# A change to a kernel

A Trainium2 kernel in raw Bass. Each change is traced through the code before it is run; then its result is given, and at the end why.

## The inputs

The reference program's inputs, by name, type and shape:

~~~text
L0_attn_x: float32 [16, 256, 128]
L0_attn_w_q: float32 [128, 128]
L0_attn_w_k: float32 [128, 32]
L0_attn_w_v: float32 [128, 32]
L0_attn_w_o: float32 [128, 128]
L0_ffn_ln1_g: float32 [128]
L0_ffn_ln1_b: float32 [128]
L0_ffn_ln2_g: float32 [128]
L0_ffn_ln2_b: float32 [128]
L0_ffn_wq: float32 [128, 128]
L0_ffn_bq: float32 [128]
L0_ffn_wk: float32 [128, 128]
L0_ffn_bk: float32 [128]
L0_ffn_wv: float32 [128, 128]
L0_ffn_bv: float32 [128]
L0_ffn_wo: float32 [128, 128]
L0_ffn_bo: float32 [128]
L0_ffn_gate_w: float32 [128, 8]
L0_ffn_gate_b: float32 [8]
L0_ffn_w1: float32 [8, 128, 512]
L0_ffn_b1: float32 [8, 512]
L0_ffn_w2: float32 [8, 512, 128]
L0_ffn_b2: float32 [8, 128]
~~~

## The kernel

This version passes the check below. Parts that the changes do not touch are left out, as marked.

~~~python
from contextlib import ExitStack
import numpy as np
import concourse.bass as bass
from concourse import mybir
ALU = mybir.AluOpType
ACT = mybir.ActivationFunctionType
F32 = mybir.dt.float32
F16 = mybir.dt.float16
BF16 = mybir.dt.bfloat16
I32 = mybir.dt.int32
X = mybir.AxisListType.X
P = 128
B, S, D = 16, 256, 128
NH, NKV, HD = 16, 4, 8
G = NH // 4
T = S // P
# ... lines 17 to 19 left out
EPS = 1e-5
ISQ = 1.0 / np.sqrt(np.float32(HD))
MS = 64.0
HQ = T * NH
HK = T * NKV
HA = HQ + HK
HT = NH + NKV
TOK = B * S
REGION = TOK + P
SLOTS = TOK // P + E - 1
IDLE = SLOTS - TOK // P
ROWS = E * REGION + IDLE * P
# ... lines 32 to 38 stand in the diff
    cos, sin = np.cos(at).astype(np.float32), np.sin(at).astype(np.float32)
    cos = np.concatenate([cos, cos], 1).reshape(T, P, HD)
    sin = np.concatenate([-sin, sin], 1).reshape(T, P, HD)
    def spread(a):
        return np.broadcast_to(a.transpose(1, 0, 2)[:, :, None, :], (P, T, HT, HD)).reshape(P, -1)
    p = np.arange(P)[:, None]
    e = np.arange(E)
    rows = lambda a: np.broadcast_to(np.asarray(a, np.float32).reshape(1, -1), (P, np.size(a)))
    small = dict(
        revexp=rows(np.tile(E - e, 2)),
        base=rows(e * REGION),
        ids=(np.arange(2)[:, None] * S + np.arange(T)[None, :] * P).reshape(1, -1) + p - 2 * S,
        part=p,
        steps=rows(np.tile(np.arange(TOK // P) * P, (E, 1))),
        ends=rows(np.tile(np.arange(TOK // P) * P + P - 1, (E, 1))),
        upto=rows(e[None, :] <= e[:, None]),
# ... lines 55 to 60 stand in the diff
    return dict(
        c_rope=np.ascontiguousarray(np.concatenate([spread(cos), spread(sin)], 1), np.float32),
# ... lines 63 to 67 left out
        self.sem, self.names = sem, names.split()
    def upto(self, n, name):
        return n * len(self.names) + self.names.index(name) + 1
class PlanSteps:
    def __init__(self, sem, names, after):
        self.sem = sem
        self.names = [names.split() + after.split() for _ in PLANS[:-1]] + [names.split()]
    def upto(self, k, name):
        return sum(len(names) for names in self.names[:k]) + self.names[k].index(name) + 1
def wait(eng, steps, n, name):
    if n >= 0:
        eng.wait_ge(steps.sem, steps.upto(n, name))
def wait_turn(eng, sem, n, buffers, each):
    eng.wait_ge(sem, (n // buffers + 1) * each)
RINGS = {'s': 2, 'p': 2}
RING_OF = dict(a="p", b="s", d_mx="s", d="p", e="s", p="p", g="p")
PLANS = [(7, 0, 9), (11, 9, 17), (14, 17, 23), (15, 23, SLOTS)]
# ... lines 85 to 92 left out
ORDER = {
    "a_load": (0, 180, 160, 3120, 3100, 7360, 10240, 13500, 16700, 19500, 22940, 25580, 28980, 31980, 36580, 39280),
    "w_fill": (20, 40, 60, 80, 100, 120, 220, 240, 280, 300, 320, 340, 360, 380, 520, 540, 560, 580, 600, 620, 720,
# ... lines 96 to 138 left out
        57360, 57460, 57480, 57500, 57520, 57540, 57560, 57740, 57760, 57780, 57800, 57820, 57840, 58180, 58200,
        58220, 58340, 58360, 58380, 58620, 59020, 59800, 59840, 59940, 60080, 61300, 61740, 61760, 61780, 61800,
# ... lines 141 to 158 stand in the diff
        46340),
    "b_sc1": (1000, 1880, 4520, 8380, 11620, 14820, 16600, 19320, 22680, 26780, 30480, 33660, 37720, 39820, 42660,
# ... lines 161 to 416 left out
    "q_pad3": (53104,),
    "q_pad4": (53105,),
# ... lines 419 to 424 stand in the diff
        return LATE[name]
    return RING_OF.get(name[:4]) or RING_OF[name[0]]
def plan_of(s):
    return next(k for k, (_, lo, hi) in enumerate(PLANS) if lo <= s < hi)
def batch_order():
    steps = [(rank, name, n) for name, ranks in ORDER.items()
             for n, rank in zip(ONLY.get(name, range(len(ranks))), ranks)]
    return [(name, n) for _, name, n in sorted(steps)]
def post_ln_block(nc, x, w_q, w_k, w_v, w_o, ln1_g, ln1_b, ln2_g, ln2_b, wq, bq, wk, bk, wv, bv, wo, bo,
                  gate_w, gate_b, w1, b1, w2, b2, c_rope, c_square, c_small, out):
    with ExitStack() as ctx:
        def sb(name, shape, dt=F32):
            return ctx.enter_context(nc.sbuf_tensor(name, shape, dt))
# ... lines 438 to 441 left out
        def steps(name, names):
            return Steps(sem(name), names)
# ... lines 444 to 449 left out
        identh = sb("identh", [P, P], F16)
        blank = sb("blank", [P, 512], F16)
        rope = sb("rope", [P, 2, HA * HD])
        small = sb("small", [P, sum(NCONST.values())])
# ... lines 454 to 456 left out
        w_out2 = sb("w_out2", [P, D])
# ... lines 458 to 463 stand in the diff
        w_down = sb("w_down", [P, E * FF])
# ... lines 465 to 470 left out
        xT = sb("xT", [P, S])
# ... lines 472 to 484 stand in the diff
        p1 = sb("p1", [P, 6, 1024])
        sums1 = sb("sums1", [P, 512])
        rec1 = sb("rec1", [P, T * NH])
        o1 = sb("o1", [P, T, D])
        oT1 = sb("oT1", [P, S])
        r1 = sb("r1", [P, 2, T, D])
        st1 = sb("st1", [P, T, 6])
        mv1 = sb("mv1", [P, 2, T, 2])
        ve1 = sb("ve1", [P, 2, T])
        rl1 = sb("rl1", [P, 2, 2, T])
        x1 = sb("x1", [P, 4, T, D])
        x1b = sb("x1b", [P, 4, T, D])
        xh2 = sb("xh2", [P, T, D])
        hnT = sb("hnT", [P, S])
        qk2 = sb("qk2", [P, 2 * HQ * HD])
        stack2 = sb("stack2", [P, 2 * HQ, 32], F16)
        qs2 = sb("qs2", [P, 2, G, S], F16)
# ... lines 502 to 505 left out
        mT2 = sb("mT2", [NH, 2, S], F16)
# ... lines 507 to 513 left out
        mv3 = sb("mv3", [P, T, 2])
        ve3 = sb("ve3", [P, T])
# ... lines 516 to 518 left out
        lg = sb("lg", [P, T, E])
        top = sb("top", [P, T])
        eq = sb("eq", [P, T, E])
        rev = sb("rev", [P, T, E])
        top2 = sb("top2", [P, T])
        hot = sb("hot", [P, T, E])
        rb = sb("rb", [P, T, 2, E])
        place = sb("place", [P, T, E])
        posf = sb("posf", [P, T])
        pos = sb("pos", [P, 2, T], I32)
        fr = sb("fr", [P, E + 1])
        fdiff = sb("fdiff", [P, E])
        given = sb("given", [P, E + 1])
# ... lines 532 to 560 left out
        const = {}
        for k, n in NCONST.items():
            const[k] = small[:, o:o + n]
            o += n
        eye, before, ones = (ident[:, j * P:(j + 1) * P] for j in range(3))
        qkv1_in, consts_in, weights_in, experts_in = sem("qkv1_in"), sem("consts_in"), sem("weights_in"), sem("experts_in")
        idle_rows = sem("idle_rows")
# ... lines 568 to 609 stand in the diff
        pads_out = sem("pads_out")
# ... lines 611 to 651 left out
        READER = dict(a_xT=(a_s, "xT"), a_qkv=(a_v, "in"), a_qT=(a_wq, "qT"), a_kT=(a_wk, "kT"), d_xT=(d_s, "xT"),
# ... lines 653 to 660 left out
        for j, (name, n) in enumerate(order):
            if name == "w_fill":
                user = next((step for step in order[j:] if step[0] in READER and ring_of(*step) == "p"), None)
# ... lines 664 to 674 left out
        def bank(name, n):
            k = ring_of(name, n)
            return ring[k][turn[name, n] % RINGS[k]]
# ... lines 678 to 688 left out
        def _(sp):
# ... lines 690 to 692 left out
            def a_load(n):
                if n == 4:
                    for dst, src in EXPERTS:
                        sp.dma_start(dst, src).then_inc(experts_in, 16)
                if n == 5:
                    sp.wait_ge(s_v.sem, s_v.upto(0, "padcol"))
                    for j in range(IDLE):
                        sp.dma_start(routed[E * REGION + j * P:E * REGION + (j + 1) * P, :], padrow[:, :]
                                     ).then_inc(idle_rows, 16)
                wait(sp, c_v, n - 4, "res")
                if n > 0:
# ... lines 704 to 712 stand in the diff
                    load_x(0)
            for dst, src in BIASES:
                sp.dma_start(dst, src).then_inc(weights_in, 16)
            def g_row(s):
                k = plan_of(s)
                sp.wait_ge(r_v.sem, r_v.upto(k, "row"))
                for n in (PLANS[k][0] - 1, PLANS[k][0]):
                    wait_turn(sp, rows_out[n % 2], n, 2, 16 * T)
# ... lines 721 to 725 left out
                at = sp.value_load(slots[0:1, 1, s:s + 1], min_val=0, max_val=ROWS - P)
# ... lines 727 to 732 left out
            def q_pad(n, e):
                sp.wait_ge(pad_v.sem, pad_v.upto(0, "rows"))
                at = sp.value_load(padpos[0:1, e:e + 1], min_val=0, max_val=E * REGION - PADS * P)
# ... lines 736 to 738 left out
            parts = dict(a_load=a_load, d_m=d_m, g_row=g_row, g_w=g_w)
            numbered(parts, "q_pad", E, q_pad)
            pipeline(parts)
            for q in range(4):
                sp.wait_ge(y_out[q], 16 * len(range(q, SLOTS, 4)))
            sp.wait_ge(pads_out, 16 * E)
            sp.wait_ge(idle_rows, 16 * IDLE)
        @block.tensor
        def _(pe):
            pe.wait_ge(qkv1_in, 16 * len(QKV1))
            def claim(name, n):
                k = ring_of(name, n)
                before = turn[name, n] - RINGS[k]
# ... lines 752 to 757 stand in the diff
                shape, user, at = fillers[k]
                claim(user, at)
                spare = bank(user, at)
# ... lines 761 to 766 left out
            def a_xT(n):
# ... lines 768 to 771 left out
                mm.then_inc(a_t.sem, 1)
            def a_qkv(n):
                pe.wait_ge(a_s.sem, a_s.upto(n, "xT"))
                claim("a_qkv", n)
                for t in range(T):
                    mm = nc.tensor.matmul(bank("a_qkv", n)[:, t * 256:t * 256 + 192], xT[:, t * P:(t + 1) * P], w_qkv1[:],
# ... lines 778 to 784 stand in the diff
                    for t in range(T):
                        h = t * HT + 4 * g
                        mm = nc.tensor.transpose(bankh("a_qT", n)[:, g * S + t * P:g * S + t * P + P],
                                                 stack1[:, h:h + 4, :].rearrange("p h e -> p (h e)"), identh[:])
                mm.then_inc(a_u.sem, 1)
            def a_kT(n):
# ... lines 791 to 793 left out
                    mm = nc.tensor.transpose(bankh("a_kT", n)[:, t * P:t * P + P],
                                             stack1[:, h:h + 4, :].rearrange("p h e -> p (h e)"), identh[:])
                mm.then_inc(a_u.sem, 1)
            def b_sc(n, u):
# ... lines 798 to 802 left out
                for j in range(2):
                    i = 2 * (u // 3) + j
                    if k < 2:
                        keys, rows = 0, qs1[32 * i:32 * i + 32, n % 2, 2 * k:2 * k + 2, :].rearrange("p g s -> p (g s)")
                    else:
                        keys, rows = 1, qs1[32 * i:32 * i + 32, n % 2, :, P:S]
# ... lines 809 to 812 left out
            def c_pv(n, k):
                half, v = k // 2, k % 2
# ... lines 815 to 845 left out
                pe.wait_ge(c_s.sem, c_s.upto(n, "sum"))
# ... lines 847 to 855 left out
            def d_xT(n):
                pe.wait_ge(c_v.sem, c_v.upto(n, "xh"))
                claim("d_xT", n)
                for t in range(T):
                    mm = nc.tensor.transpose(bank("d_xT", n)[:, t * P:(t + 1) * P], xh2[:, t, :], eye)
# ... lines 861 to 866 left out
            def turn_stack(first, preph):
                for g in range(G):
                    for t in range(T):
                        h = first + t * NH + 4 * g
                        mm = nc.tensor.transpose(preph[:, g * S + t * P:g * S + t * P + P],
# ... lines 872 to 878 stand in the diff
                claim("d_kT", n)
                turn_stack(HQ, bankh("d_kT", n))
# ... lines 881 to 893 left out
            def d_mT(n):
                pe.wait_ge(m_v.sem, m_v.upto(n, "nm"))
                claim("d_mT", n)
                for t in range(T):
                    mm = nc.tensor.transpose(bank("d_mT", n)[0:NH, t * P:(t + 1) * P], nm2[:, t, :], eye)
# ... lines 899 to 905 stand in the diff
                    for j in range(2):
                        i, g = 2 * (u // 2 % 2) + j, 2 * half + v
                        mm = nc.tensor.matmul(bank(f"e_sc{u}", n)[:, j * 512 + v * S:j * 512 + (v + 1) * S],
                                              kc2[32 * i:32 * i + 32, n % 2, g, keys * P:(keys + 1) * P],
                                              qs2[32 * i:32 * i + 32, n % 2, g, :], start=True, stop=True)
                mm.then_inc(e_t.sem, 1)
            def f_pv(n, k):
                half, v = k // 2, k % 2
                if v == 0:
                    pe.wait_ge(e_s.sem, e_s.upto(n, f"exp{4 * half + 3}"))
                if k == 0:
                    wait(pe, f_v, n - 1, "rb1")
                for keys in range(T):
                    for c in range(4):
                        u, at = 4 * half + 2 * (c % 2) + keys, v * 512 + c // 2 * S
# ... lines 921 to 925 left out
                pe.wait_ge(f_s.sem, f_s.upto(n, "sum"))
# ... lines 927 to 934 left out
                pe.wait_ge(f_v.sem, f_v.upto(n, "xh"))
# ... lines 936 to 945 left out
                pe.wait_ge(f_v.sem, f_v.upto(n, "hot"))
# ... lines 947 to 979 left out
            parts = dict(a_xT=a_xT, a_qkv=a_qkv, a_qT=a_qT, a_kT=a_kT, c_ob=c_ob, c_oT=c_oT, c_y=c_y, d_xT=d_xT,
# ... lines 981 to 990 left out
        def _(act):
            for dst, src in CONSTS:
                act.dma_start(dst, src).then_inc(consts_in, 16)
            for dst, src in WEIGHTS:
                act.dma_start(dst, src).then_inc(weights_in, 16)
# ... lines 996 to 1001 stand in the diff
                nc.scalar.activation(p1[:, u], bank(f"b_sc{u}", n)[:], ACT.Tanh, scale=float(ISQ / CAP)).then_inc(b_s.sem, 1)
            def b_exp(n, u):
                act.wait_ge(b_s.sem, b_s.upto(n, f"tanh{u}"))
                nc.scalar.activation(p1[:, u], p1[:, u], ACT.Exp, scale=CAP).then_inc(b_x.sem, 1)
            def c_sum(n):
                act.wait_ge(c_t.sem, c_t.upto(n, "pv3"))
                wait(act, c_t, n - 1, "ob")
                nc.scalar.copy(sums1[:], out1[:]).then_inc(c_s.sem, 1)
            def c_oTc(n):
                act.wait_ge(c_t.sem, c_t.upto(n, "oT"))
                nc.scalar.copy(oT1[:], out1[:, 0:S]).then_inc(c_s.sem, 1)
# ... lines 1013 to 1025 stand in the diff
                wait(act, f_t, n - 1, f"pv{u // 4 * 2 + 1}")
                nc.scalar.activation(p2[:, u], bank(f"e_sc{u}", n)[:], ACT.Exp, scale=float(ISQ)).then_inc(e_s.sem, 1)
            def f_sum(n):
                act.wait_ge(f_t.sem, f_t.upto(n, "pv3"))
                wait(act, f_t, n - 1, "ob")
                nc.scalar.copy(sums2[:], out2[:]).then_inc(f_s.sem, 1)
            def f_oTc(n):
                act.wait_ge(f_t.sem, f_t.upto(n, "oT"))
                nc.scalar.copy(oT2[:], out2[:, 0:S]).then_inc(f_s.sem, 1)
# ... lines 1035 to 1041 left out
            def g_hTc(s):
                act.wait_ge(hT_t.sem, hT_t.upto(s, "x"))
                wait(act, up_t, s - 2, "x")
                nc.scalar.activation(t_hT[:, s % 2, :], bank("g_hT", s)[:, 0:P], ACT.Identity, scale=ln_cols[:, 2:3],
                                     bias=ln_cols[:, 3:4]).then_inc(hT_s.sem, 1)
            def g_mid(s):
# ... lines 1048 to 1051 left out
                wait(act, down_t, s - 2, "x")
                for c in range(FC):
                    last = nc.scalar.activation(t_midT[:, s % 2, c * P:(c + 1) * P],
# ... lines 1055 to 1061 stand in the diff
            numbered(parts, "e_exp", 8, e_exp)
            pipeline(parts)
        @block.vector
        def _(dve):
            dve.wait_ge(qkv1_in, 16 * len(QKV1))
            nc.vector.tensor_copy(identh[:], eye).then_inc(s_v.sem, 1)
            dve.wait_ge(consts_in, 16 * len(CONSTS))
            nc.vector.tensor_copy(rb[:, 1, 1, :], const["base"]).then_inc(s_v.sem, 1)
            nc.vector.memset(row[:, :, :, D * 2 + 1:], 0.0).then_inc(s_v.sem, 1)
            nc.vector.tensor_copy(row[:, :, :, 2 * D:2 * D + 1],
                                  const["ids"].rearrange("p (b t a) -> p b t a", b=2, a=1)).then_inc(s_v.sem, 1)
            nc.vector.memset(padrow[:], 0.0).then_inc(s_v.sem, 1)
            dve.wait_ge(s_v.sem, s_v.upto(0, "pad"))
            nc.vector.memset(padrow[:, 2 * D:2 * D + 1], float(TOK)).then_inc(s_v.sem, 1)
# ... lines 1076 to 1081 stand in the diff
            def a_rope(n):
                dve.wait_ge(a_t.sem, a_t.upto(n, "qkv"))
                wait(dve, c_t, n - 2, "pv3")
                got = bank("a_qkv", n)[:].rearrange("p (t e) -> p t e", t=T)
                nc.vector.tensor_copy(
                    v1[:, n % 2].rearrange("p t i v (z y) -> p t i (v z) y", y=16)[:, :, :, 0::3, 0:HD],
                    got[:, :, D + 32:D + 64].rearrange("p t (i a e) -> p t i a e", i=NKV, a=1).broadcast_to([P, T, NKV, 2, HD]))
                nc.vector.tensor_tensor(rot1[:], got[:, :, 0:HT * HD], cosines, ALU.mult)
                q4 = got[:, :, 0:HT * HD].rearrange("p t (h a e) -> p t h a e", a=2, e=HD // 2)
                s4 = sw1[:].rearrange("p t (h a e) -> p t h a e", a=2, e=HD // 2)
# ... lines 1092 to 1112 stand in the diff
                                        ).then_inc(root_v.sem, 1)
                y, known = guess1[:, 1].bitcast(F32), "guess"
                for k in range(3):
# ... lines 1116 to 1122 stand in the diff
                        nc.vector.scalar_tensor_tensor(turns1[:, k], root1[:, 1], 1.5, y, ALU.add, ALU.mult
                                                       ).then_inc(root_v.sem, 1)
                        y, known = turns1[:, k], f"y{k}"
                    else:
                        nc.vector.scalar_tensor_tensor(rs1[:], root1[:, 1], 1.5, y, ALU.add, ALU.mult
# ... lines 1128 to 1133 stand in the diff
                dve.wait_ge(a_v.sem, a_v.upto(n, "qn"))
                wait(dve, a_u, n - 1, "kT")
                nc.vector.tensor_copy(stack1[:, :, 0:HD], qn1[:]).then_inc(a_v.sem, 1)
# ... lines 1137 to 1142 stand in the diff
                nc.vector.tensor_copy(qs1[:, n % 2].rearrange("p g s -> p (g s)"), bankh("a_qT", n)).then_inc(a_wq.sem, 1)
            def a_kTc(n):
                dve.wait_ge(a_u.sem, a_u.upto(n, "kT"))
                wait(dve, b_t, n - 2, "sc5")
                nc.vector.tensor_copy(kT1[:, n % 2, :], bankh("a_kT", n)[:, 0:S]).then_inc(a_wk.sem, 1)
            def d_qTc(n):
                dve.wait_ge(d_u.sem, d_u.upto(n, "qT"))
                wait(dve, e_t, n - 2, "sc7")
                nc.vector.tensor_copy(qs2[:, n % 2].rearrange("p g s -> p (g s)"), bankh("d_qT", n)).then_inc(d_wq.sem, 1)
# ... lines 1152 to 1159 left out
                dve.wait_ge(st.sem, st.upto(n, "rec"))
# ... lines 1161 to 1163 left out
            def c_o(n):
                dve.wait_ge(c_t.sem, c_t.upto(n, "ob"))
                normalise(out1, rec1, o1, n, c_v)
            def moments(r, st_, mv, n, steps_):
# ... lines 1168 to 1170 left out
                dve.wait_ge(steps_.sem, steps_.upto(n, "st"))
# ... lines 1172 to 1174 left out
            def c_r(n):
                dve.wait_ge(c_t.sem, c_t.upto(n, "y"))
                wait(dve, c_p, n - 2, "x1")
                nc.vector.tensor_tensor(r1[:, n % 2], out1[:, 0:T * D].rearrange("p (t d) -> p t d", t=T), xs[:, n % 4],
                                        ALU.add).then_inc(c_v.sem, 1)
# ... lines 1180 to 1189 stand in the diff
                                                   ALU.subtract, ALU.mult)
                return last
            def c_xh(n):
                dve.wait_ge(c_p.sem, c_p.upto(n, "rstd"))
                wait(dve, d_t, n - 1, "xT")
                norm(lambda t: xh2[:, t, :], r1[:, n % 2], mv1[:, n % 2], rl1[:, n % 2, 1]).then_inc(c_v.sem, 1)
            def d_b(n, t):
                dve.wait_ge(d_t.sem, d_t.upto(n, f"qkv{t}"))
                if t == 0:
                    wait(dve, f_t, n - 2, "pv3")
# ... lines 1200 to 1204 left out
                nc.vector.tensor_tensor(
                    halves(v2[:, n % 2, t]), bank(f"d_qkv{t}", n)[:, 2 * D:3 * D].rearrange("p (c v e) -> p c v e", c=8, v=2),
                    b_qkv2[:, 2 * D:3 * D].rearrange("p (c v e) -> p c v e", c=8, v=2), ALU.add).then_inc(d_v.sem, 1)
            def d_hi(n):
                dve.wait_ge(d_v.sem, d_v.upto(n, "qkv1"))
                wait(dve, d_u, n - 1, "kT")
                q3 = qk2[:].rearrange("p (h e) -> p h e", e=HD)
                nc.vector.tensor_copy(stack2[:, :, 0:HD], q3).then_inc(d_v.sem, 1)
            def d_lo(n):
                dve.wait_ge(d_v.sem, d_v.upto(n, "hi"))
                q3 = qk2[:].rearrange("p (h e) -> p h e", e=HD)
                nc.vector.tensor_tensor(stack2[:, 0:HQ, 2 * HD:3 * HD], q3[:, 0:HQ], stack2[:, 0:HQ, 0:HD],
# ... lines 1217 to 1222 stand in the diff
                    wait(dve, m_v, n - 1, "nm")
                t, pair, k = j // 4, j // 2 % 2, j % 2
                nc.vector.tensor_reduce(mx2[:, t, 2 * pair:2 * pair + 2, 2 * k:2 * k + 2],
                                        bank(f"d_mx{j}", n)[:].rearrange("p (z g s) -> p z g s", z=2, g=2),
                                        X, ALU.max).then_inc(m_v.sem, 1)
            def d_nm(n):
                dve.wait_ge(m_v.sem, m_v.upto(n, "max7"))
                wait(dve, n_t, n - 1, "mT")
# ... lines 1231 to 1236 left out
            def f_r(n):
                dve.wait_ge(f_t.sem, f_t.upto(n, "y"))
                dve.wait_ge(c_p.sem, c_p.upto(n, "x1b"))
                wait(dve, f_p, n - 2, "sum")
                nc.vector.tensor_tensor(r2[:, n % 2], out2[:, 0:T * D].rearrange("p (t d) -> p t d", t=T), x1b[:, n % 4],
                                        ALU.add).then_inc(f_v.sem, 1)
# ... lines 1243 to 1250 stand in the diff
                    wait_turn(dve, rows_out[n % 2], n - 2, 2, 16 * T)
                norm(lambda t: row[:, n % 2, t, 0:D], r2[:, n % 2], mv3, rl3).then_inc(f_v.sem, 1)
            def f_pick(n):
# ... lines 1254 to 1256 left out
                nc.vector.tensor_tensor(lg[:], out2[:, 0:T * E].rearrange("p (t e) -> p t e", t=T), b_gate[:],
                                        ALU.add).then_inc(f_v.sem, 1)
                dve.wait_ge(f_v.sem, f_v.upto(n, "lg"))
                nc.vector.tensor_reduce(top[:], lg[:], X, ALU.max).then_inc(f_v.sem, 1)
                dve.wait_ge(f_v.sem, f_v.upto(n, "top"))
                nc.vector.tensor_tensor(eq[:], lg[:], spread(top), ALU.is_ge).then_inc(f_v.sem, 1)
                dve.wait_ge(f_v.sem, f_v.upto(n, "eq"))
                nc.vector.tensor_tensor(rev[:], eq[:], const["revexp"].rearrange("p (t e) -> p t e", t=T),
                                        ALU.mult).then_inc(f_v.sem, 1)
                dve.wait_ge(f_v.sem, f_v.upto(n, "rev"))
                nc.vector.tensor_reduce(top2[:], rev[:], X, ALU.max).then_inc(f_v.sem, 1)
                dve.wait_ge(f_v.sem, f_v.upto(n, "top2"))
# ... lines 1269 to 1273 left out
                        dve.wait_ge(f_v.sem, f_v.upto(n, "rb0"))
# ... lines 1275 to 1278 left out
                dve.wait_ge(f_v.sem, f_v.upto(n, "rb1"))
                nc.vector.tensor_tensor(place[:], rb[:, :, 0, :], hot[:], ALU.mult).then_inc(f_v.sem, 1)
                dve.wait_ge(f_v.sem, f_v.upto(n, "place"))
                nc.vector.tensor_reduce(posf[:], place[:], X, ALU.add).then_inc(f_v.sem, 1)
                dve.wait_ge(f_v.sem, f_v.upto(n, "posf"))
# ... lines 1284 to 1290 left out
            def p_plan(n):
                k = [last for last, *_ in PLANS].index(n)
                last, lo, hi = PLANS[k]
                c, final = hi - lo, k == LAST
                if k == 0:
                    dve.wait_ge(s_v.sem, s_v.upto(0, "given"))
                dve.wait_ge(f_v.sem, f_v.upto(n, "rb1"))
                rows = rb[:, 1, 1, :]
# ... lines 1299 to 1309 left out
                nc.vector.tensor_tensor(below[:], const["upto"].rearrange("p (e k) -> p e k", e=E),
                                        under(ntile[:], E), ALU.mult).then_inc(r_v.sem, 1)
# ... lines 1312 to 1331 left out
                nc.vector.tensor_tensor(slots[:, 1, lo:hi], slotf[:, 0:c], const["slotrow"][:, 0:c], ALU.add
                                        ).then_inc(r_v.sem, 1)
# ... lines 1334 to 1345 left out
                dve.wait_ge(parts_v.sem, parts_v.upto(0, "top"))
# ... lines 1347 to 1360 left out
            def g_z(s):
# ... lines 1362 to 1367 left out
                dve.wait_ge(z_v.sem, z_v.upto(s, "st"))
                nc.vector.bn_aggr(t_mv[:, h, :], t_st[:, h, :]).then_inc(z_v.sem, 1)
                dve.wait_ge(z_v.sem, z_v.upto(s, "mv"))
                nc.vector.tensor_scalar(t_ve[:, h, :], t_mv[:, h, 1:2], EPS, None, ALU.add).then_inc(z_v.sem, 1)
# ... lines 1372 to 1374 left out
            def g_y(s):
                h = s % 2
# ... lines 1377 to 1383 stand in the diff
            numbered(parts, "d_max", 8, d_max)
            pipeline(parts)
        @block.gpsimd
        def _(pool):
# ... lines 1388 to 1390 left out
            nc.gpsimd.memset(stack2[:, :, 3 * HD:], 0.0).then_inc(s_p.sem, 1)
# ... lines 1392 to 1397 left out
                                 1.0).then_inc(s_p.sem, 1)
            nc.gpsimd.memset(stack2[:, HQ:, 3 * HD:3 * HD + 1], MS).then_inc(s_p.sem, 1)
# ... lines 1400 to 1417 stand in the diff
                    w = p1[:, u].rearrange("p (i s) -> p i s", i=4)[:, :, 0:P]
                else:
                    w = p1[:, u].rearrange("p (i s) -> p i s", i=8)
# ... lines 1421 to 1427 stand in the diff
                if n == 0:
                    pool.wait_ge(weights_in, WEIGHTS_IN)
                pool.wait_ge(c_p.sem, c_p.upto(n, "rstd"))
                wait(pool, f_v, n - 4, "x2")
                wait(pool, f_p, n - 4, "sum")
                for t in range(T):
                    last = nc.gpsimd.tensor_scalar(x1[:, n % 4, t, :], r1[:, n % 2, t, :], mv1[:, n % 2, t, 0:1],
                                                   rl1[:, n % 2, 0, t:t + 1], ALU.subtract, ALU.mult)
                last.then_inc(c_p.sem, 1)
                pool.wait_ge(c_p.sem, c_p.upto(n, "x1"))
# ... lines 1438 to 1449 stand in the diff
                if n >= 2:
                    wait_turn(pool, rows_out[n % 2], n - 2, 2, 16 * T)
                nc.gpsimd.tensor_tensor(row[:, n % 2, :, D:2 * D], x1[:, n % 4], r2[:, n % 2], ALU.add).then_inc(f_p.sem, 1)
                if n == 0:
                    pool.wait_ge(s_v.sem, s_v.upto(0, "padcol"))
                nc.gpsimd.tensor_scalar(row[:, n % 2, :, 2 * D], row[:, n % 2, :, 2 * D], float(2 * S), None, ALU.add
                                        ).then_inc(f_p.sem, 1)
# ... lines 1457 to 1459 left out
                pool.wait_ge(f_v.sem, f_v.upto(n, "pos"))
                pool.wait_ge(f_p.sem, f_p.upto(n, "id"))
# ... lines 1462 to 1465 left out
            def g_rs(s):
                pool.wait_ge(z_v.sem, z_v.upto(s, "ve"))
                nc.gpsimd.tensor_tensor(t_rs[:, s % 2, :], t_ve[:, s % 2, :], half[:, 0:1], ALU.pow
                                        ).then_inc(rstd_p.sem, 1)
            def g_out(s):
                pool.wait_ge(y_v.sem, y_v.upto(s, "y"))
                pool.indirect_dma_start(
# ... lines 1473 to 1479 stand in the diff
_INS = ["L0_attn_x", "L0_attn_w_q", "L0_attn_w_k", "L0_attn_w_v", "L0_attn_w_o", "L0_ffn_ln1_g", "L0_ffn_ln1_b",
# ... lines 1481 to 1496 left out
~~~

## The check

Each version is built for the chip and then run in the instruction-level simulator with its race detector on. The run must end, and the outputs must be finite and agree with the reference within bounds. A version can fail by a data race, a semaphore race, a deadlock, NaN or inf, wrong values, a read of memory that it has not written, or a refusal by the build. The simulator fills memory that was never written with NaN and refuses most reads of bytes that still belong to an earlier tile.

## Change 1, to the kernel above

~~~diff
--- before.py
+++ after.py
@@ -32,7 +32,7 @@
 ROW = 264
 PADS = 5
 NCONST = dict(revexp=2 * E, base=E, ids=4, part=1, steps=E * (TOK // P), ends=E * (TOK // P), upto=E * E, slot=SLOTS * E,
-              slotrow=SLOTS, half=HA)
+              slotrow=SLOTS, half=HA, more=2 * T)
 def constants():
     inv = 1.0 / np.float32(10000.0) ** (np.arange(0, HD, 2, dtype=np.float32) / np.float32(HD))
     at = np.arange(S, dtype=np.float32)[:, None] * inv[None, :].astype(np.float32)
@@ -55,6 +55,7 @@
         slot=rows(np.repeat(np.arange(SLOTS), E)),
         slotrow=rows(np.arange(SLOTS) * P),
         half=rows(np.full(HA, -0.5)),
+        more=rows([EPS] * T + [EPS * EPS / (1.0 + EPS)] * T),
     )
     small = np.concatenate([np.asarray(small[k], np.float32).reshape(P, n) for k, n in NCONST.items()], 1)
     q = np.arange(P)
@@ -141,18 +142,23 @@
         62460, 62480, 62500, 62520, 62540, 62560),
     "a_xT": (140, 400, 1240, 3820, 4480, 9780, 10940, 15000, 17880, 20960, 23780, 27940, 31160, 34980, 37460, 40780),
     "a_xTc": (200, 480, 1320, 3900, 4560, 9920, 12600, 15500, 18280, 21340, 24320, 27960, 31360, 35160, 37500, 40860),
-    "a_qkv": (260, 640, 2040, 4200, 6960, 10700, 13800, 16920, 19820, 23200, 26300, 29840, 33400, 37060, 40300, 42580),
-    "a_rope": (420, 680, 2100, 4260, 7120, 10840, 14120, 17260, 19920, 23380, 26520, 29900, 33780, 37220, 40360, 42720),
-    "a_sum": (440, 700, 2620, 4620, 7440, 10980, 14140, 17400, 20480, 23500, 27060, 30300, 33980, 37240, 40560, 42760),
+    "a_qkv": (260, 640, 2040, 4200, 6960, 10700, 13800, 16920, 19820, 23200, 26300, 29840, 33400, 37060, 40300,
+        42580),
+    "a_rope": (420, 680, 2100, 4260, 7120, 10840, 14120, 17260, 19920, 23380, 26520, 29900, 33780, 37220, 40360,
+        42720),
     "a_root": (460, 1020),
     "a_split": (500, 1060, 3400, 6280, 8160, 12080, 15100, 18080, 21480, 25040, 27860, 31700, 35560, 38240, 41600,
         44280),
     "a_stack": (660, 1260, 3940, 6460, 8180, 12340, 15180, 18420, 21600, 25600, 28280, 32320, 35980, 38480, 41700,
         44420),
-    "a_qT": (840, 1440, 4040, 6760, 8440, 12680, 15400, 18740, 22000, 25860, 28900, 32740, 36340, 38820, 42140, 44900),
-    "a_kT": (880, 1760, 4180, 7340, 8800, 13320, 16120, 18860, 22300, 26340, 29760, 33180, 36480, 38940, 42380, 44940),
-    "a_qTc": (900, 1800, 4100, 6800, 8520, 12840, 15580, 19120, 22240, 25960, 29260, 32780, 36460, 38860, 42220, 45100),
-    "a_kTc": (920, 1820, 4220, 7480, 9300, 13340, 16240, 18980, 22500, 26480, 29800, 33320, 36600, 39220, 42440, 45120),
+    "a_qT": (840, 1440, 4040, 6760, 8440, 12680, 15400, 18740, 22000, 25860, 28900, 32740, 36340, 38820, 42140,
+        44900),
+    "a_kT": (880, 1760, 4180, 7340, 8800, 13320, 16120, 18860, 22300, 26340, 29760, 33180, 36480, 38940, 42380,
+        44940),
+    "a_qTc": (900, 1800, 4100, 6800, 8520, 12840, 15580, 19120, 22240, 25960, 29260, 32780, 36460, 38860, 42220,
+        45100),
+    "a_kTc": (920, 1820, 4220, 7480, 9300, 13340, 16240, 18980, 22500, 26480, 29800, 33320, 36600, 39220, 42440,
+        45120),
     "b_sc0": (940, 1860, 4500, 7860, 11020, 14200, 16440, 19280, 22580, 26560, 30160, 33380, 37540, 39460, 42620,
         45880),
     "b_tanh0": (960, 1920, 4660, 8000, 11120, 14280, 16620, 19560, 22660, 26620, 30280, 33480, 37600, 39600, 42680,
@@ -419,6 +425,11 @@
     "q_pad5": (53106,),
     "q_pad6": (53107,),
     "q_pad7": (53108,),
+    "a_add": (440, 700, 2620, 4620, 7440, 10980, 14140, 17400, 20480, 23500, 27060, 30300, 33980, 37240, 40560,
+        42760),
+    "a_red": (440, 700, 2620, 4620, 7440, 10980, 14140, 17400, 20480, 23500, 27060, 30300, 33980, 37240, 40560,
+        42760),
+    "a_sq": (261, 641, 2041, 4201, 6961, 10701, 13801, 16921, 19821, 23201, 26301, 29841, 33401, 37061, 40301, 42581),
 }
 def ring_of(name, n):
     if name in LATE and n >= PLANS[-1][1]:
@@ -458,6 +469,7 @@
         b_qkv2 = sb("b_qkv2", [P, 3 * D])
         b_out2 = sb("b_out2", [P, D])
         ln_cols = sb("ln_cols", [P, 4])
+        gain2 = sb("gain2", [P, 1])
         w_gate = sb("w_gate", [P, E])
         b_gate = sb("b_gate", [P, T, E])
         w_up = sb("w_up", [P, 8, FF])
@@ -472,13 +484,13 @@
         rot1 = sb("rot1", [P, T, HT * HD])
         sw1 = sb("sw1", [P, T, HT * HD])
         ss1 = sb("ss1", [P, HA])
-        ms1 = sb("ms1", [P, HA])
         rs1 = sb("rs1", [P, HA])
         guess1 = sb("guess1", [P, 2, HA], I32)
         root1 = sb("root1", [P, 2, HA])
         turns1 = sb("turns1", [P, 2, HA])
         qn1 = sb("qn1", [P, HA, HD])
         stack1 = sb("stack1", [P, HA, 32], F16)
+        sq1 = sb("sq1", [P, T, HT, HD + 1])
         qs1 = sb("qs1", [P, 2, G, S], F16)
         kT1 = sb("kT1", [P, 2, S], F16)
         v1 = sb("v1", [P, 2, T, NKV, 2, 32])
@@ -568,42 +580,44 @@
         x_in = [sem(f"x_in{j}") for j in range(4)]
         m_in = [sem(f"m_in{j}") for j in range(2)]
         rows_out = [sem(f"rows_out{j}") for j in range(2)]
-        s_v = steps("s_v", "identh base tail ids pad padcol fr frend given")
+        s_v = steps("s_v", "identh base tail ids pad padcol fr frend given eps")
         s_p = steps("s_p", "blank v1 v2 k2 v1a v1b v2a v2b ms")
         a_t = steps("a_t", "xT qkv")
         a_u = steps("a_u", "qT kT")
         a_s = steps("a_s", "xT")
         root_v = steps("root_v", "shift guess yy0 ym0 y0 yy1 ym1 y1 yy2 ym2")
-        a_v = steps("a_v", "in rot sq sum ms qn hi lo")
+        a_v = steps("a_v", "in rot qn hi lo stack")
+        a_q = steps("a_q", "sq")
+        a_m = steps("a_m", "sum")
         a_wq = steps("a_wq", "qT")
         a_wk = steps("a_wk", "kT")
-        a_p = steps("a_p", "rms stack")
+        a_p = steps("a_p", "rms")
         b_t = steps("b_t", "sc0 sc1 sc2 sc3 sc4 sc5")
         b_s = steps("b_s", "tanh0 tanh1 tanh2 tanh3 tanh4 tanh5")
         b_x = steps("b_x", "exp0 exp1 exp2 exp3 exp4 exp5")
         b_p = steps("b_p", "mask0 mask1 mask2 mask3 mask4 mask5")
         c_t = steps("c_t", "pv0 pv1 pv2 pv3 ob oT y")
         c_s = steps("c_s", "sum oT")
-        c_v = steps("c_v", "rec o res st mv ve0 ve1 xh")
-        c_p = steps("c_p", "rstd x1 x1b")
+        c_v = steps("c_v", "rec o res st mv xh")
+        c_p = steps("c_p", "more rstd x1 x1b")
+        gain_s = steps("gain_s", "gain")
         MAXES = " ".join(f"max{j}" for j in range(8))
         d_t = steps("d_t", "xT qkv0 qkv1")
         d_u = steps("d_u", "qT kT")
         n_t = steps("n_t", "mT")
         d_s = steps("d_s", "xT")
         n_s = steps("n_s", "mT")
-        d_v = steps("d_v", "qkv0 qkv1 hi lo")
+        d_v = steps("d_v", "qkv0 qkv1 hi lo stack")
         d_wq = steps("d_wq", "qT")
         d_wk = steps("d_wk", "kT")
-        d_p = steps("d_p", "stack")
         m_t = steps("m_t", MAXES)
         m_v = steps("m_v", MAXES + " nm")
         e_t = steps("e_t", " ".join(f"sc{j}" for j in range(8)))
         e_s = steps("e_s", " ".join(f"exp{j}" for j in range(8)))
         f_t = steps("f_t", "pv0 pv1 pv2 pv3 ob oT y hT gate rank")
         f_s = steps("f_s", "sum oT hT")
-        f_v = steps("f_v", "rec o x2 st mv ve xh lg top eq rev top2 hot rb0 rb1 place posf pos")
-        f_p = steps("f_p", "rstd sum id")
+        f_v = steps("f_v", "rec o x2 st mv xh lg top eq rev top2 hot rb0 rb1 place posf pos")
+        f_p = steps("f_p", "ve rstd sum id")
         parts_v = steps("parts_v", "clear top rest middle1 middle2 less low pick")
         r_v = PlanSteps(sem("r_v"), "dist fdiff full ntile below jump csum leap passed pjump e r e7 first es row", "given taken took fr")
         pad_v = steps("pad_v", "rows")
@@ -704,9 +718,8 @@
                     load_x(n)
             def d_m(n):
                 sp.wait_ge(n_s.sem, n_s.upto(n, "mT"))
-                for i in range(4):
-                    sp.dma_start(qs2[32 * i + 24:32 * i + 25, n % 2, :, :], mT2[4 * i:4 * i + 4, n % 2, :]
-                                 ).then_inc(m_in[n % 2], 16)
+                sp.dma_start(qs2[24:P:32, n % 2, :, :], mT2[:, n % 2, :]
+                             ).then_inc(m_in[n % 2], 16)
             for j, (dst, src) in enumerate(QKV1):
                 sp.dma_start(dst, src).then_inc(qkv1_in, 16)
                 if j == 0:
@@ -752,6 +765,8 @@
                 if before >= 0:
                     user, at = turns[k][before]
                     wait(pe, READER[user][0], at, READER[user][1])
+                    if user == "a_qkv":
+                        wait(pe, a_q, at, "sq")
             def w_fill(k):
                 if k == 0:
                     pe.wait_ge(s_p.sem, s_p.upto(0, "blank"))
@@ -778,7 +793,7 @@
                                           start=True, stop=True)
                 mm.then_inc(a_t.sem, 1)
             def a_qT(n):
-                pe.wait_ge(a_p.sem, a_p.upto(n, "stack"))
+                pe.wait_ge(a_v.sem, a_v.upto(n, "stack"))
                 pe.wait_ge(s_v.sem, s_v.upto(0, "identh"))
                 claim("a_qT", n)
                 for g in range(G):
@@ -872,7 +887,7 @@
                                                  stack2[:, h:h + 4, :].rearrange("p h e -> p (h e)"), identh[:])
                 mm.then_inc(d_u.sem, 1)
             def d_qT(n):
-                pe.wait_ge(d_p.sem, d_p.upto(n, "stack"))
+                pe.wait_ge(d_v.sem, d_v.upto(n, "stack"))
                 claim("d_qT", n)
                 turn_stack(0, bankh("d_qT", n))
             def d_kT(n):
@@ -899,7 +914,7 @@
                 mm.then_inc(n_t.sem, 1)
             def e_sc(n, u):
                 if u == 0:
-                    wait_turn(pe, m_in[n % 2], n, 2, 64)
+                    wait_turn(pe, m_in[n % 2], n, 2, 16)
                 claim(f"e_sc{u}", n)
                 half, keys = u // 4, u % 2
                 for v in range(2):
@@ -996,6 +1011,11 @@
             def a_xTc(n):
                 act.wait_ge(a_t.sem, a_t.upto(n, "xT"))
                 nc.scalar.copy(xT[:], bank("a_xT", n)[:, 0:S]).then_inc(a_s.sem, 1)
+            def a_sq(n):
+                act.wait_ge(a_t.sem, a_t.upto(n, "qkv"))
+                wait(act, a_m, n - 1, "sum")
+                nc.scalar.activation(sq1[:, :, :, 0:HD], bank("a_qkv", n)[:].rearrange("p (t h e) -> p t h e", t=T, e=HD)[:, :, 0:HT, :],
+                                     ACT.Square, scale=float(HD) ** -0.5).then_inc(a_q.sem, 1)
             def b_tanh(n, u):
                 act.wait_ge(b_t.sem, b_t.upto(n, f"sc{u}"))
                 wait(act, c_t, n - 1, f"pv{u // 3 * 2 + 1}")
@@ -1013,13 +1033,16 @@
             def d_xTc(n):
                 if n == 0:
                     act.wait_ge(weights_in, WEIGHTS_IN)
+                    nc.scalar.activation(gain2[:], ln_cols[:, 0:1], ACT.Identity, scale=(1.0 + EPS) ** -0.5
+                                         ).then_inc(gain_s.sem, 1)
+                    act.wait_ge(gain_s.sem, gain_s.upto(0, "gain"))
                 act.wait_ge(d_t.sem, d_t.upto(n, "xT"))
-                nc.scalar.activation(hnT[:], bank("d_xT", n)[:, 0:S], ACT.Identity, scale=ln_cols[:, 0:1],
+                nc.scalar.activation(hnT[:], bank("d_xT", n)[:, 0:S], ACT.Identity, scale=gain2[:],
                                      bias=ln_cols[:, 1:2]).then_inc(d_s.sem, 1)
             def d_mTc(n):
                 act.wait_ge(n_t.sem, n_t.upto(n, "mT"))
                 if n >= 2:
-                    wait_turn(act, m_in[n % 2], n - 2, 2, 64)
+                    wait_turn(act, m_in[n % 2], n - 2, 2, 16)
                 nc.scalar.copy(mT2[:, n % 2, :], bank("d_mT", n)[0:NH, 0:S]).then_inc(n_s.sem, 1)
             def e_exp(n, u):
                 act.wait_ge(e_t.sem, e_t.upto(n, f"sc{u}"))
@@ -1055,7 +1078,7 @@
                                                 bank("g_up", s)[:, c * P:(c + 1) * P],
                                                 ACT.Relu, bias=b_up[:, bass.ds(e * FC + c, 1)])
                 last.then_inc(relu_s.sem, 1)
-            parts = dict(a_xTc=a_xTc, c_sum=c_sum, c_oTc=c_oTc, d_xTc=d_xTc, d_mTc=d_mTc, f_sum=f_sum, f_oTc=f_oTc,
+            parts = dict(a_xTc=a_xTc, a_sq=a_sq, c_sum=c_sum, c_oTc=c_oTc, d_xTc=d_xTc, d_mTc=d_mTc, f_sum=f_sum, f_oTc=f_oTc,
                          f_hTc=f_hTc, p_bTc=p_bTc, g_hTc=g_hTc, g_mid=g_mid)
             numbered(parts, "b_tanh", 6, b_tanh)
             numbered(parts, "b_exp", 6, b_exp)
@@ -1076,6 +1099,8 @@
             nc.vector.tensor_copy(fr[:, 0:E], const["base"]).then_inc(s_v.sem, 1)
             nc.vector.memset(fr[:, E:], float(E * REGION)).then_inc(s_v.sem, 1)
             nc.vector.memset(given[:], 0.0).then_inc(s_v.sem, 1)
+            nc.vector.memset(sq1[:, :, :, HD:], EPS).then_inc(s_v.sem, 1)
+            dve.wait_ge(s_v.sem, s_v.upto(0, "eps"))
             dve.wait_ge(s_p.sem, s_p.upto(0, "ms"))
             cosines = rope[:, 0, :].rearrange("p (t e) -> p t e", t=T)
             sines = rope[:, 1, :].rearrange("p (t h a e) -> p t h a e", t=T, a=2, e=HD // 2)
@@ -1092,21 +1117,18 @@
                 nc.vector.tensor_tensor(s4[:, :, :, 0, :], q4[:, :, :, 1, :], sines[:, :, :, 0, :], ALU.mult)
                 nc.vector.tensor_tensor(s4[:, :, :, 1, :], q4[:, :, :, 0, :], sines[:, :, :, 1, :], ALU.mult
                                         ).then_inc(a_v.sem, 1)
-            def a_sum(n):
+            def a_add(n):
                 dve.wait_ge(a_v.sem, a_v.upto(n, "in"))
                 nc.vector.tensor_tensor(rot1[:], rot1[:], sw1[:], ALU.add).then_inc(a_v.sem, 1)
-                dve.wait_ge(a_v.sem, a_v.upto(n, "rot"))
-                nc.vector.tensor_tensor(sw1[:], rot1[:], rot1[:], ALU.mult).then_inc(a_v.sem, 1)
-                dve.wait_ge(a_v.sem, a_v.upto(n, "sq"))
-                nc.vector.tensor_reduce(ss1[:], sw1[:].rearrange("p t (h e) -> p (t h) e", e=HD), X, ALU.add
-                                        ).then_inc(a_v.sem, 1)
-                dve.wait_ge(a_v.sem, a_v.upto(n, "sum"))
+            def a_red(n):
+                dve.wait_ge(a_q.sem, a_q.upto(n, "sq"))
                 wait(dve, a_p, n - 1, "rms")
-                nc.vector.tensor_scalar(ms1[:], ss1[:], 1.0 / HD, EPS, ALU.mult, ALU.add).then_inc(a_v.sem, 1)
+                nc.vector.tensor_reduce(ss1[:], sq1[:].rearrange("p t h e -> p (t h) e"), X, ALU.add
+                                        ).then_inc(a_m.sem, 1)
             def a_root(n):
-                dve.wait_ge(a_v.sem, a_v.upto(n, "ms"))
+                dve.wait_ge(a_m.sem, a_m.upto(n, "sum"))
                 wait(dve, root_v, n - 1, "ym2")
-                nc.vector.tensor_scalar(guess1[:, 0], ms1[:].bitcast(I32), 1, None, ALU.logical_shift_right
+                nc.vector.tensor_scalar(guess1[:, 0], ss1[:].bitcast(I32), 1, None, ALU.logical_shift_right
                                         ).then_inc(root_v.sem, 1)
                 dve.wait_ge(root_v.sem, root_v.upto(n, "shift"))
                 nc.vector.tensor_scalar(guess1[:, 1], guess1[:, 0], -1.0, float(0x5f3759df), ALU.mult, ALU.add
@@ -1116,7 +1138,7 @@
                     dve.wait_ge(root_v.sem, root_v.upto(n, known))
                     nc.vector.tensor_tensor(root1[:, 0], y, y, ALU.mult).then_inc(root_v.sem, 1)
                     dve.wait_ge(root_v.sem, root_v.upto(n, f"yy{k}"))
-                    nc.vector.scalar_tensor_tensor(root1[:, 1], root1[:, 0], -0.5, ms1[:], ALU.mult, ALU.mult
+                    nc.vector.scalar_tensor_tensor(root1[:, 1], root1[:, 0], -0.5, ss1[:], ALU.mult, ALU.mult
                                                    ).then_inc(root_v.sem, 1)
                     dve.wait_ge(root_v.sem, root_v.upto(n, f"ym{k}"))
                     if k < 2:
@@ -1128,6 +1150,7 @@
                                                        ).then_inc(a_p.sem, 1)
             def a_split(n):
                 dve.wait_ge(a_p.sem, a_p.upto(n, "rms"))
+                dve.wait_ge(a_v.sem, a_v.upto(n, "rot"))
                 nc.vector.tensor_tensor(qn1[:], rot1[:].rearrange("p t (h e) -> p (t h) e", e=HD),
                                         rs1[:].rearrange("p (h a) -> p h a", a=1).broadcast_to([P, HA, HD]),
                                         ALU.mult).then_inc(a_v.sem, 1)
@@ -1137,6 +1160,12 @@
                 dve.wait_ge(a_v.sem, a_v.upto(n, "hi"))
                 nc.vector.tensor_tensor(stack1[:, :, 3 * HD:], qn1[:], stack1[:, :, 0:HD], ALU.subtract
                                         ).then_inc(a_v.sem, 1)
+            def a_stack(n):
+                dve.wait_ge(a_v.sem, a_v.upto(n, "lo"))
+                s4 = stack1[:].rearrange("p (t h) (a e) -> p t h a e", t=T, e=HD)
+                nc.vector.tensor_copy(s4[:, :, 0:NH, 1:3, :], s4[:, :, 0:NH, 0::3, :])
+                nc.vector.tensor_copy(s4[:, :, NH:, 1, :], s4[:, :, NH:, 3, :])
+                nc.vector.tensor_copy(s4[:, :, NH:, 2, :], s4[:, :, NH:, 0, :]).then_inc(a_v.sem, 1)
             def a_qTc(n):
                 dve.wait_ge(a_u.sem, a_u.upto(n, "qT"))
                 wait(dve, b_t, n - 2, "sc5")
@@ -1180,10 +1209,6 @@
             def c_mo(n):
                 dve.wait_ge(c_v.sem, c_v.upto(n, "res"))
                 moments(r1[:, n % 2], st1, mv1[:, n % 2], n, c_v)
-                dve.wait_ge(c_v.sem, c_v.upto(n, "mv"))
-                nc.vector.tensor_scalar(ve1[:, 0, :], mv1[:, n % 2, :, 1], EPS, None, ALU.add).then_inc(c_v.sem, 1)
-                nc.vector.tensor_scalar(ve1[:, 1, :], mv1[:, n % 2, :, 1], 1.0 + EPS, EPS * EPS, ALU.mult, ALU.add
-                                        ).then_inc(c_v.sem, 1)
             def norm(dst, src, mv, rl):
                 for t in range(T):
                     last = nc.vector.tensor_scalar(dst(t), src[:, t, :], mv[:, t, 0:1], rl[:, t:t + 1],
@@ -1217,6 +1242,10 @@
                                         ALU.subtract)
                 nc.vector.tensor_tensor(stack2[:, HQ:, HD:2 * HD], q3[:, HQ:], stack2[:, HQ:, 0:HD],
                                         ALU.subtract).then_inc(d_v.sem, 1)
+            def d_stack(n):
+                dve.wait_ge(d_v.sem, d_v.upto(n, "lo"))
+                nc.vector.tensor_copy(stack2[:, 0:HQ, HD:2 * HD], stack2[:, 0:HQ, 0:HD])
+                nc.vector.tensor_copy(stack2[:, HQ:, 2 * HD:3 * HD], stack2[:, HQ:, 0:HD]).then_inc(d_v.sem, 1)
             def d_max(n, j):
                 dve.wait_ge(m_t.sem, m_t.upto(n, f"max{j}"))
                 if j == 0:
@@ -1243,8 +1272,6 @@
             def f_mo(n):
                 dve.wait_ge(f_v.sem, f_v.upto(n, "x2"))
                 moments(r2[:, n % 2], st3, mv3, n, f_v)
-                dve.wait_ge(f_v.sem, f_v.upto(n, "mv"))
-                nc.vector.tensor_scalar(ve3[:], mv3[:, :, 1], EPS, None, ALU.add).then_inc(f_v.sem, 1)
             def f_ln(n):
                 dve.wait_ge(f_p.sem, f_p.upto(n, "rstd"))
                 if n >= 2:
@@ -1377,7 +1404,7 @@
                 dve.wait_ge(rstd_p.sem, rstd_p.upto(s, "x"))
                 nc.vector.tensor_scalar(t_y[:, s % 4, :], t_z[:, h, :], t_mv[:, h, 0:1], t_rs[:, h, :],
                                         ALU.subtract, ALU.mult).then_inc(y_v.sem, 1)
-            parts = dict(a_rope=a_rope, a_sum=a_sum, a_root=a_root, a_split=a_split, a_qTc=a_qTc, a_kTc=a_kTc, c_o=c_o, c_r=c_r,
+            parts = dict(a_rope=a_rope, a_add=a_add, a_red=a_red, a_root=a_root, a_split=a_split, a_stack=a_stack, d_stack=d_stack, a_qTc=a_qTc, a_kTc=a_kTc, c_o=c_o, c_r=c_r,
                          c_mo=c_mo, c_xh=c_xh, d_hi=d_hi, d_lo=d_lo, d_qTc=d_qTc, d_kTc=d_kTc, d_nm=d_nm, f_o=f_o,
                          f_r=f_r, f_mo=f_mo, f_ln=f_ln, f_pick=f_pick, f_place=f_place, p_plan=p_plan, p_parts=p_parts, g_z=g_z, g_y=g_y)
             numbered(parts, "d_b", 2, d_b)
@@ -1400,18 +1427,9 @@
             pool.wait_ge(consts_in, 16 * len(CONSTS))
             half = const["half"]
             def a_pow(n):
-                pool.wait_ge(a_v.sem, a_v.upto(n, "ms"))
+                pool.wait_ge(a_m.sem, a_m.upto(n, "sum"))
                 wait(pool, a_v, n - 1, "qn")
-                nc.gpsimd.tensor_tensor(rs1[:], ms1[:], half, ALU.pow).then_inc(a_p.sem, 1)
-            def move(dst, src):
-                return nc.gpsimd.tensor_scalar(dst, src, 1.0, None, ALU.mult)
-            def a_stack(n):
-                pool.wait_ge(a_v.sem, a_v.upto(n, "lo"))
-                s4 = stack1[:].rearrange("p (t h) e -> p t h e", t=T)
-                move(s4[:, :, 0:NH, HD:2 * HD], s4[:, :, 0:NH, 0:HD])
-                move(s4[:, :, 0:NH, 2 * HD:3 * HD], s4[:, :, 0:NH, 3 * HD:])
-                move(s4[:, :, NH:, HD:2 * HD], s4[:, :, NH:, 3 * HD:])
-                move(s4[:, :, NH:, 2 * HD:3 * HD], s4[:, :, NH:, 0:HD]).then_inc(a_p.sem, 1)
+                nc.gpsimd.tensor_tensor(rs1[:], ss1[:], half, ALU.pow).then_inc(a_p.sem, 1)
             def b_mask(n, u):
                 pool.wait_ge(b_x.sem, b_x.upto(n, f"exp{u}"))
                 if u % 3 < 2:
@@ -1421,7 +1439,10 @@
                 nc.gpsimd.affine_select(out=w, in_=w, compare_op=ALU.is_ge, fill=0.0, base=0,
                                         pattern=[[0, w.shape[1]], [1, P]], channel_multiplier=-1).then_inc(b_p.sem, 1)
             def c_pow(n):
-                pool.wait_ge(c_v.sem, c_v.upto(n, "ve1"))
+                pool.wait_ge(c_v.sem, c_v.upto(n, "mv"))
+                nc.gpsimd.tensor_tensor(ve1[:], mv1[:, n % 2, :, 1].rearrange("p (a t) -> p a t", a=1).broadcast_to([P, 2, T]),
+                                        const["more"].rearrange("p (k t) -> p k t", t=T), ALU.add).then_inc(c_p.sem, 1)
+                pool.wait_ge(c_p.sem, c_p.upto(n, "more"))
                 nc.gpsimd.tensor_tensor(rl1[:, n % 2].rearrange("p k t -> p (k t)"), ve1[:].rearrange("p k t -> p (k t)"),
                                         half[:, 0:2 * T], ALU.pow).then_inc(c_p.sem, 1)
             def c_x1(n):
@@ -1438,12 +1459,10 @@
                 nc.gpsimd.tensor_tensor(x1b[:, n % 4], x1[:, n % 4],
                                         b_out2[:].rearrange("p (a d) -> p a d", a=1).broadcast_to([P, T, D]),
                                         ALU.add).then_inc(c_p.sem, 1)
-            def d_stack(n):
-                pool.wait_ge(d_v.sem, d_v.upto(n, "lo"))
-                move(stack2[:, 0:HQ, HD:2 * HD], stack2[:, 0:HQ, 0:HD])
-                move(stack2[:, HQ:, 2 * HD:3 * HD], stack2[:, HQ:, 0:HD]).then_inc(d_p.sem, 1)
             def f_pow(n):
-                pool.wait_ge(f_v.sem, f_v.upto(n, "ve"))
+                pool.wait_ge(f_v.sem, f_v.upto(n, "mv"))
+                nc.gpsimd.tensor_scalar(ve3[:], mv3[:, :, 1], EPS, None, ALU.add).then_inc(f_p.sem, 1)
+                pool.wait_ge(f_p.sem, f_p.upto(n, "ve"))
                 nc.gpsimd.tensor_tensor(rl3[:], ve3[:], half[:, 0:T], ALU.pow).then_inc(f_p.sem, 1)
             def f_res(n):
                 pool.wait_ge(f_v.sem, f_v.upto(n, "x2"))
@@ -1473,7 +1492,7 @@
                     out=out_d, out_offset=bass.IndirectOffsetOnAxis(ap=t_idx[:, s % 4:s % 4 + 1], axis=0),
                     in_=t_y[:, s % 4, :], in_offset=None, bounds_check=TOK - 1, oob_is_err=False
                 ).then_inc(y_out[s % 4], 16)
-            parts = dict(g_rs=g_rs, g_out=g_out, a_pow=a_pow, a_stack=a_stack, c_pow=c_pow, c_x1=c_x1, d_stack=d_stack, f_pow=f_pow,
+            parts = dict(g_rs=g_rs, g_out=g_out, a_pow=a_pow, c_pow=c_pow, c_x1=c_x1, f_pow=f_pow,
                          f_res=f_res, f_scatter=f_scatter)
             numbered(parts, "b_mask", 6, b_mask)
             pipeline(parts)
~~~

### Trace

1. Hunks in order.
- NCONST and `constants()`: new `more`, 4 columns, at the end of `small`.
- ORDER: `a_sum` goes; `a_add`, `a_red`, `a_sq` come; other rows are only rewrapped.
- Buffers: `gain2` [P,1] and `sq1` [P,2,20,9] come; `ms1` goes.
- Semaphores: `a_q`, `a_m`, `gain_s` come; `d_p` goes; the lists of `s_v`, `a_v`, `a_p`, `c_v`, `c_p`, `d_v`, `f_v`, `f_p` change.
- SP: four DMAs from `mT2` into `qs2` become one; turns go from 64 to 16.
- PE: `claim` gets a second wait for `a_qkv`; `a_qT` and `d_qT` wait on DVE stacks.
- ACT: `a_sq`, `gain2`, and the 16 in `d_mTc`.
- DVE: pad memset, `a_add`, `a_red`, `ss1` for `ms1`, `a_stack`, `d_stack`; variance adds removed.
- Pool: `a_pow` on `ss1`; the variance adds move into `c_pow` and `f_pow`; the stacks are gone.

2. Constants. `rows([EPS] * T + [...] * T)` gives (128, 4), matching `more=2*T`. The offsets of older entries stay. `"p (k t) -> p k t"` with t=2 gives [P,2,2], the shape of `ve1`.

3. Can the squares be taken before rotation? Both halves use the same cos, with sin negated on the first half, so each pair is rotated and a head's sum of squares is kept. `scale=float(HD) ** -0.5` gives x²/8 and the ninth column adds EPS once. Eight squares plus the pad sum to mean square + EPS, the old `ms1`. The bank view is (t=2, h=32, e=8), with heads 0:20 covering columns 0:160 of each 256. This matches `got[:, :, 0:HT * HD]`.

4. Who writes the pad? `memset(sq1[:, :, :, HD:], EPS)` is the tenth `s_v` increment, after `given`, matching the list. DVE waits on `eps` before its parts, and `a_red` runs on DVE. ACT writes only 0:HD. Earlier `s_v` positions do not move.

5. `sq1` and `ss1` reuse. `a_sq(0)` waits for `a_t` 2; `a_red(0)` waits for `a_q` 1 and raises `a_m` to 1; `a_sq(1)` waits for `a_m` 1. At n=7, `a_sq` waits for `a_m` 7, and at 15 for 15. `a_red(n)` waits for `rms(n-1)`, count n. For n=1 that increment follows the wait on `ym2`, the last read of `ss1`. For later n, `a_pow` itself reads `ss1` and increments. No overwrite is early.

6. Can the two writers of `a_p` race? Two `a_root` ranks suggest n=0 and 1 on DVE and the rest on Pool; `ONLY` is left out. `a_pow(2)` waits for `a_m` 3 and then `qn(1)`, and `a_split(1)` waited for `rms(1)` first. So count 3 follows count 2. The old `a_root(1)` wait on `ms` also protected `rs1`. Now `a_split(0)`, at rank 500, itself waits for `qn(0)` before `hi`, and `a_root(1)` is at 1020, so `rs1` has been read.

7. `a_v` is now `in rot qn hi lo stack`, all DVE. Does `a_stack(n)` always precede `a_rope(n+1)`? 660<680, 1260<2100, 3940<4260, 6460<7120, 8180<10840, 12340<14120, 15180<17260, 18420<19920, 21600<23380, 25600<26520, 28280<29900, 32320<33780, 35980<37220, 38480<40360, 41700<42720. Equal ranks of `a_add` and `a_red` sort by name, and `a_split` waits for `rot` explicitly. The next rope overwrites `rot1` after `a_split` has waited for `qn`.

8. `a_stack` contents. The Q copy sends blocks 0 and 3 (`0::3`) to 1 and 2, as the old moves did. For K, 3 goes to 1 and 0 to 2, also as before. Source and destination blocks are disjoint. The Q copy has four free dims. That is within the 4-D operand layout the Trainium skill gives under "SBUF — State Buffer", with dim 0 stepping one row. RAW is closed by the wait on `lo`. Old transposes are closed by `wait(dve, a_u, n - 1, "kT")` in `a_split`. Only the last copy increments; VectorE is a strict FIFO, and the PE waits for that last copy.

9. `d_stack` waits for `lo`, copies Q hi to block 1 and K hi to block 2, and leaves block 3 alone. `d_hi` waited for the previous `kT`. The Pool presets were waited for by DVE through `s_p` `ms`. The count needs `d_stack(n)` before `d_b(n+1, 0)` on DVE; those ranks are left out, so this stays open without evidence against it.

10. Bank release. `a_qkv` now has readers on DVE and ACT. `claim` waits for `READER` `in` and then `a_q` `sq` at the same `at`. `w_fill` goes through `claim` too, so no PE write can reach the bank early. Could the extra wait cycle? `a_sq` sits one rank above its `a_qkv` and below every later PE claimant. Its `a_m(n-1)` dependency is lower: 640/641 against 440, 4201 against 2620, 42581 against 40560. `a_red(n)` comes after `a_sq(n)`: 440 against 261, 42760 against 42581. No cycle appears.

11. May ACT and DVE read that bank together? `a_sq(n)` and `a_rope(n)` both wait for `a_t` `qkv`, and nothing orders them. The Trainium skill's "PSUM — Partial Sum Buffer" states that read against read on one bank and quadrant raises `PSUM_COLLISION` on silicon and may return wrong data. This is a real chip hazard. The check is the simulator's race detector. Neither access changes bytes, and no printed line shows it rejecting two reads. The hazard stays the main risk for B.

12. The `qs2` DMA. Destination `[24:P:32]` is partitions 24, 56, 88, 120, each with 4×256 halves; the source is 16 rows of 256. Row 4i+g lands in partition 32i+24, group g, as before. The old pair was also [1,4,256] against [4,256], with equal element counts. Both sides change partition only through dim 0, as the Trainium skill's "DMA: Bandwidth & Descriptors" asks. For n=0 the turn is 16; for n=14, eighth use of slot 0, it is 128. Both `e_sc` and `d_mTc` use 16.

13. Second normalisation. The old factor was (v(1+e)+e²)^-½. The new one is (v+e²/(1+e))^-½, with (1+e)^-½ in `gain2`; the product is equal. `gain2` is written after `WEIGHTS_IN`, and ACT waits for `gain_s` before using it. The bias is unscaled, as it should be.

14. `c_pow`. It waits for `mv(n)`, count 6n+5, which includes `xh(n-1)` at 6n, so `rl1` slot n%2 was read by `c_xh(n-2)`. Its new read of `mv1` precedes `x1` on `c_p`, and `c_r(n)` waits for `x1(n-2)`. It waits for `more` before the pow. The Pool operands are all SBUF.

15. `f_pow`. `mv3` has one buffer and a new Pool reader. `f_ln(n)` waits for `rstd(n)`, which follows the wait on `ve`, so `f_mo(n+1)` cannot overwrite it early. `mv(n)` implies `xh(n-1)`, so `rl3` is free. The lists lose `ve` from `f_v` and gain it in `f_p`, matching the increments.

16. Weighing. The arithmetic, lifetimes and visible counts close. Ranked risks are the unordered double read in step 11, then the unseen `d_stack` ranks. The riskiest new access for memory order is ACT's read of the `a_qkv` bank; it is closed against overwriting by `wait(pe, a_q, at, "sq")`. The forecast is a pass in the simulator, with the silicon hazard still standing.

Verdict before the run: it passes the check (chance of passing: 77 in 100).

### Result

The version failed with a data race.

~~~text
PsumBankConflict: PSUM bank conflict (core 0): Activation READ(ring_p1) and the earlier DVE READ(ring_p1) both use PSUM bank 5, partitions 0-31, and nothing orders them: the earlier instruction is DVE instruction #14 and engine Activation is only synchronized with DVE instructions through #0.
Prior Instruction I-12669 : DVE TensorTensor out=[dt.float32@sw1_set+4:[[320, 128], [8, 40], [1, 4]]] in=[dt.float32@ring_p1_set:[[512, 128], [256, 2], [8, 20], [1, 4]], dt.float32@rope_set+324:[[640, 128], [8, 40], [1, 4]]] op=AluOpType.mult  update:S[a_v]++1
Current Instruction I-9814 : ACT Activation wait:S[a_t]>=2 out=[dt.float32@sq1_set:[[360, 128], [9, 40], [1, 8]]] in=[dt.float32@ring_p1_set:[[512, 128], [256, 2], [1, 160]], 0, 0.3535533905932738, 0] func=ActivationFunctionType.Square  update:S[a_q]++1
~~~

## Trying a fix

Step 11 found this fault. Activation I-9814 is `a_sq`, reading `ring_p1`, bank 5, after `a_t` 2; DVE I-12669, instruction #14, is `a_rope`'s first `s4` product, ending in `update:S[a_v]++1`. Making `a_rope` wait for `sq` orders all its bank reads.

~~~diff
--- before.py
+++ after.py
@@ -1107,4 +1107,5 @@
             def a_rope(n):
                 dve.wait_ge(a_t.sem, a_t.upto(n, "qkv"))
+                dve.wait_ge(a_q.sem, a_q.upto(n, "sq"))
                 wait(dve, c_t, n - 2, "pv3")
                 got = bank("a_qkv", n)[:].rearrange("p (t e) -> p t e", t=T)
~~~

The wait stands before all four reads of the bank in `a_rope`, so ACT finishes first. It adds no increment and no space. A cycle is unlikely: `a_sq(n)` ranks below `a_rope(n)`, 261 against 420 and 42581 against 42720, and its own wait is for `a_red(n-1)`, earlier on DVE. The larger risk is a hidden second fault, such as the left-out `d_stack` ranks against the fixed count order of `d_v`. Chance of passing: 80 in 100.

The patched version passed the check.

The pass confirms that ordering the two reads is enough for this check; the left-out `d_stack` ranks brought no fault there. The patched version was not run on a chip. The patch is a cure: every DVE read of the bank follows ACT's, and only that overlap is given up. One slip in the cause: I-12669 is not "`a_rope`'s first `s4` product". Its output `sw1_set+4` and input `rope_set+324` are those of the second.

## Why change 1 failed

The deciding rule is that two engines on one PSUM bank and quadrant must be ordered, reads against reads included. It comes from the Trainium skill's "PSUM — Partial Sum Buffer". Before the change DVE alone read the `a_qkv` bank: the squares were taken from `rot1` in SBUF. The page measured ScalarE-read with VectorE-read raising `PSUM_COLLISION`, status 1004, with mostly wrong data. This kernel on a chip: not run.

The trace in hindsight. Step 11 went wrong in its conclusion, not in its tracing. It found the exact pair, said "nothing orders them" and cited the page's read-against-read rule. It then set the fault aside with "Neither access changes bytes, and no printed line shows it rejecting two reads."

That assumed, unchecked, that the race detector looks only for changed bytes. Nothing in the text of the check says so, and the cited page counts two reads of one bank as a collision. The two waits on `a_t`, with nothing between ACT and DVE, were enough to forecast a failure.

Step 16 repeated the error when it forecast a pass. Its remark that ACT's read is "closed against overwriting by `wait(pe, a_q, at, "sq")`" is true, but that line only orders a later PE write after ACT and does nothing between ACT and DVE.

The unseen `d_stack` ranks, ranked second in step 16, were an open question and not a shown fault; the patched version leaves them alone and passes. The counts recomputed in steps 5, 12 and 14 hold. One sentence of step 5 is too wide: "For later n, `a_pow` itself reads `ss1` and increments." If `a_root` serves n=0 and n=1, as step 6 infers with `ONLY` left out, `a_red(2)` waits for the increment of `a_root(1)`, which also follows the last read of `ss1`. The conclusion of step 5 stands.

To carry over. When a change gives a PSUM bank a second reader on another engine, in the same 32-partition quadrant, check that something orders the two reads with each other, not only each with the matmul before and the overwrite after. On trn2, ScalarE and VectorE reads of one bank and quadrant collide if they run at the same time, even though no byte changes.
